# AdaLN block: multi-head attention, then windowed attention layers with gated feed-forward

A Trainium2 kernel in raw Bass, and a series of changes to it. Each change is traced through the code, then its result is given.

The kernel runs full multi-head attention over two batches of 2048 tokens, then two layers of windowed local attention and a gated GELU feed-forward, all under adaptive layer norm. Each engine has its own stream inside one block, and `phase_end` separates the phases with a drain and a barrier semaphore. In the attention loop PE writes row-maximum, turn, sum, value and output tiles into a ring of three PSUM banks, `M_BANK + r % RING`; `ring_full` counts places filled and `ring_free` counts places handed back by the vector engine. The scalar engine computes the exponentials into four `prob` buffers, Pool and the vector engine add them up, and `normalise` multiplies the raw output by the reciprocal of the sums into `oT`. Buffers of successive phases share SBUF bytes, because an allocation stack such as `att` is closed before later buffers are allocated.

## The inputs

The reference program's inputs, by name, type and shape:

~~~text
L0_attn_x: float32 [2, 2048, 256]
L0_attn_Wq: float32 [256, 1024]
L0_attn_bq: float32 [1024]
L0_attn_Wk: float32 [256, 1024]
L0_attn_bk: float32 [1024]
L0_attn_Wv: float32 [256, 1024]
L0_attn_bv: float32 [1024]
L0_attn_Wo: float32 [1024, 256]
L0_attn_bo: float32 [256]
L0_ffn_wqkv: float32 [2, 256, 1536]
L0_ffn_q_scale: float32 [2, 64]
L0_ffn_k_scale: float32 [2, 64]
L0_ffn_wo: float32 [2, 512, 256]
L0_ffn_ln_g: float32 [2, 256]
L0_ffn_ln_b: float32 [2, 256]
L0_ffn_w1: float32 [2, 256, 1364]
L0_ffn_b1: float32 [2, 1364]
L0_ffn_w2: float32 [2, 682, 256]
L0_ffn_b2: float32 [2, 256]
L0_c: float32 [2, 256]
L0_wmod: float32 [256, 1536]
~~~

## The kernel

This version passes the check below. Parts that the changes do not touch are left out, as marked.

~~~python
from contextlib import ExitStack
import numpy as np
import concourse.bass as bass
from concourse import mybir
F32 = mybir.dt.float32
F32R = mybir.dt.float32r
BF16 = mybir.dt.bfloat16
ALU = mybir.AluOpType
ACT = mybir.ActivationFunctionType
AX_X = mybir.AxisListType.X
P = 128
B, N, D = 2, 2048, 256
HALVES = D // P
T = 512
CHUNKS = N // T
EPS = 1e-5
HEADS, DH = 16, 64
PAIRS = HEADS // 2
KT = N // P
CP = CHUNKS // 2
STEPS = CP * KT
PRING = 4
SUM_DVE = (2, 5, 8, 12)
SUM_POOL = tuple(k for k in range(KT) if k not in SUM_DVE)
JOIN = -1
POOL_SEQ = SUM_POOL[1:-1] + (JOIN,) + SUM_POOL[-1:]
POOL_OPS = len(POOL_SEQ)
DVE_OPS = len(SUM_DVE)
QK_ITEMS, V_ITEMS = CHUNKS, 4
V_TILES = KT // V_ITEMS
WO_ITEMS = CHUNKS * HALVES
RING = 3
RING_MAX = KT * CHUNKS
TURN_PLACES = (2, 1)
RING_PAIR = 2 * (RING_MAX + CP) + sum(TURN_PLACES) + V_ITEMS + WO_ITEMS
RING_PRO = V_ITEMS + RING_MAX + 1
ATT_SCALE = 1.0 / np.sqrt(np.float32(DH))
LAYERS, LHEADS, WIN = 2, 8, 128
INNER = LHEADS * DH
LPAIRS = LHEADS // 2
WINDOWS = N // WIN
ALL_WINDOWS = B * WINDOWS
ALL_CHUNKS = B * CHUNKS
ITEMS = 2
SLOTS = 4
WGROUPS = WINDOWS // SLOTS
SPLIT_AT = WINDOWS - SLOTS
MASKS = 3
IH = LHEADS // ITEMS
HID = int(D * 4 * 2 / 3)
HID_TILES = [(o, min(P, HID - o)) for o in range(0, HID, P)]
HT = len(HID_TILES)
HID_LAST = HID_TILES[-1][1]
HID_COLS = HID + HT * P
QK_SCALE = 8.0
MASKED = -1.0e30
# ... lines 57 to 78 left out
def adaln_block(nc, x, Wq, bq, Wk, bk, Wv, bv, Wo, bo, wqkv, q_scale, k_scale, wo, ln_g, ln_b, w1, b1, w2, b2,
            c_in, wmod, eye, rot, masks, out):
    ctx = ExitStack()
    with ctx, nc.allow_non_contiguous_dma(reason="small per-feature vectors, a feature a partition"):
        def sb(name, shape, dt=F32, at=ctx):
            return at.enter_context(nc.sbuf_tensor(name, shape, dt))
        def sem(name):
            return ctx.enter_context(nc.semaphore(name))
# ... lines 87 to 96 left out
        gabo = sb("gabo", [P, B, HALVES])
        epst = sb("epst", [P, 1])
        exp_of_eps = sb("exp_of_eps", [P, 1])
        minus_half = sb("minus_half", [P, 1])
        bv_t = sb("bv_t", [P, PAIRS])
        norms = ExitStack()
        lnc = [sb(f"lnc{i}", [P, HALVES, T], at=norms) for i in range(2)]
        lns = [sb(f"lns{i}", [P, HALVES, T], at=norms) for i in range(2)]
        norms.close()
        wqkv_h = [sb(f"w{n}_h", [P, HALVES, T], F32R) for n in "qkv"]
        qk_sq = sb("qk_sq", [P, 2 * INNER])
        lnr = [sb(f"lnr{i}", [P, T]) for i in range(2)]
        att = ExitStack()
        hT = sb("hT", [P, HALVES, N], at=att)
        tok = [sb(f"tok{i}", [P, D], at=att) for i in range(4)]
        qhh = [sb(f"qhh{s}", [P, N], F32R, at=att) for s in range(2)]
        qlm = [sb(f"qlm{s}", [DH + 1, N], F32R, at=att) for s in range(2)]
        klh = [sb(f"klh{s}", [P, N], F32R, at=att) for s in range(2)]
        kh1 = [sb(f"kh1{s}", [DH + 1, N], F32R, at=att) for s in range(2)]
        vv = sb("vv", [P, KT, P], at=att)
        wqk_h = [sb(f"wqk{s}", [P, HALVES, P], at=att) for s in range(2)]
        wv_p = sb("wv_p", [P, HALVES, P], at=att)
        bqk_h = [sb(f"bqk{s}", [P, 1], at=att) for s in range(2)]
        wo_p = sb("wo_p", [P, D], at=att)
        prob = [sb(f"prob{i}", [P, 2 * T], at=att) for i in range(PRING)]
        acc_p = [sb(f"accp{i}", [P, 2 * T], at=att) for i in range(CP)]
        acc_d = [sb(f"accd{i}", [P, 2 * T], at=att) for i in range(CP)]
        rcp = sb("rcp", [P, T], at=att)
        o_raw = [sb(f"o_raw{i}", [P, T], at=att) for i in range(CP)]
        oT = sb("oT", [P, N], at=att)
        mx4 = sb("mx4", [P, KT, CHUNKS], at=att)
        mx1 = sb("mx1", [P, KT], at=att)
        nmx = sb("nmx", [KT, P], F32R, at=att)
        wmod_sb = hT[:, :, 0:6 * D]
        att.close()
        ffn = ExitStack()
        xf = sb("xf", [P, HALVES, B * (N + 1)], at=ffn)
        raw = ExitStack()
        wqkv_l = sb("wqkv_l", [P, HALVES, 3 * INNER], at=raw)
        raw.close()
        wqkv_low = sb("wqkv_low", [P, HALVES, 3 * INNER], F32R, at=ffn)
        wo_l = sb("wo_l", [P, LPAIRS, D], at=ffn)
        raw = ExitStack()
        w1_l = sb("w1_l", [P, HALVES, HID_COLS], at=raw)
        w2_l = sb("w2_l", [P, HT, D], at=raw)
        raw.close()
        w1_low = sb("w1_low", [P, HALVES, HID_COLS], F32R, at=ffn)
        w2_low = sb("w2_low", [P, HT, D], F32R, at=ffn)
        w1_h = sb("w1_h", [P, HALVES, HID_COLS], F32R, at=ffn)
        w2_h = sb("w2_h", [P, HT, D], F32R, at=ffn)
        vec_g = sb("vec_g", [P, HALVES], at=ffn)
        vec_b = sb("vec_b", [P, HALVES], at=ffn)
        vec_b1 = sb("vec_b1", [P, 2, HT], at=ffn)
        vec_b2 = sb("vec_b2", [P, HALVES], at=ffn)
        rot_l = sb("rot_l", [P, WINDOWS, 4, DH], at=ffn)
# ... lines 152 to 157 left out
        hc_l = [sb(f"hc_l{i}", [P, HALVES, WIN], F32R, at=both) for i in range(2)]
        qk_u = sb("qk_u", [P, 2 * INNER], at=both)
        qk_w = sb("qk_w", [P, 2 * INNER], at=both)
        ssq = sb("ssq", [P, 2 * LHEADS], at=both)
        ssc = sb("ssc", [P, 2 * LHEADS], at=both)
        rnorm = sb("rnorm", [P, 2 * LHEADS], at=both)
        k_l = sb("k_l", [P, LPAIRS, SLOTS, WIN], at=both)
        v_l = [sb(f"v_l{i}", [P, INNER], at=both) for i in range(SLOTS)]
        lp = sb("lp", [P, LHEADS, 2 * WIN], at=both)
        lpT = sb("lpT", [P, LHEADS, 2, WIN], at=both)
        lneg = sb("lneg", [P, LHEADS], at=both)
        lsum = sb("lsum", [P, LHEADS], at=both)
        lrcp = sb("lrcp", [P, LHEADS], at=both)
        oL = sb("oL", [P, LPAIRS, WIN], at=both)
        both.close()
        hn_h = [sb(f"hn_h{i}", [P, HALVES, T], F32R, at=ffn) for i in range(2)]
        hn_l = [sb(f"hn_l{i}", [P, HALVES, T], F32R, at=ffn) for i in range(2)]
        gl = [sb(f"gl{i}", [P, T], at=ffn) for i in range(2)]
        uf = [sb(f"uf{i}", [P, T], at=ffn) for i in range(2)]
        ug_h = [sb(f"ug_h{i}", [P, T], F32R, at=ffn) for i in range(3)]
        ug_l = [sb(f"ug_l{i}", [P, T], F32R, at=ffn) for i in range(3)]
        ffn.close()
        psum = ctx.enter_context(nc.psum_tensor("psum", [P, 8, T], F32))
        QK_B, V_B, OL_B, NORM_AT = 4, 6, 7, 3
        S_BANK, O_BANK, M_BANK = 0, 4, 5
        ld = sem("ld")
        cst = sem("cst")
        su_a, su_p, su_d = sem("su_a"), sem("su_p"), sem("su_d")
        bar = sem("bar")
        bar_left = sem("bar_left")
        x_in = [sem(f"x_in{i}") for i in range(4)]
        tp_full, tp_free = sem("tp_full"), sem("tp_free")
        ln_mu, ln_c, ln_sq, ln_var, ln_sd, ln_done = (sem("ln_" + s) for s in ("mu", "c", "sq", "var", "sd", "done"))
        ln_r = sem("ln_r")
        w_in = [sem(f"w_in{s}") for s in range(2)]
        wo_in, wv_in = sem("wo_in"), sem("wv_in")
        pj_full, pj_hi, pj_dup, pj_dve = sem("pj_full"), sem("pj_hi"), sem("pj_dup"), sem("pj_dve")
        ring_full, ring_free = sem("ring_full"), sem("ring_free")
        s_full, exp_done, pv_done = sem("s_full"), sem("exp_done"), sem("pv_done")
        pool_sum, dve_sum = sem("pool_sum"), sem("dve_sum")
        o_free, oT_ready = sem("o_free"), sem("oT_ready")
        mx_red, mrow = sem("mx_red"), sem("mrow")
        rcp_ok = sem("rcp_ok")
        ot_full, ot_tok = sem("ot_full"), sem("ot_tok")
        stored = [sem(f"stored{i}") for i in range(4)]
        mask_f_view = lp[:, 0:MASKS, :]
        tok_out = [lpT[:, i].rearrange("p s n -> p (s n)") for i in range(4)]
        lw_in, l1_in, msk_in, msk_ok = sem("lw_in"), sem("l1_in"), sem("msk_in"), sem("msk_ok")
        rot_ok, zp_ok = sem("rot_ok"), sem("zp_ok")
        hc_ok, qk_full, vl_full, sq_done, ss_done, rn_done = (sem(n) for n in ("hc_ok", "qk_full", "vl_full", "sq_done", "ss_done", "rn_done"))
        ru_done, rot_done, qkT_full, qkT_read, vl_read, pc_done = (sem(n) for n in ("ru_done", "rot_done", "qkT_full", "qkT_read", "vl_read", "pc_done"))
        ls_full, lneg_done, lexp_done, lrcp_done, lp_done = (sem(n) for n in ("ls_full", "lneg_done", "lexp_done", "lrcp_done", "lp_done"))
        lpT_full, lpT_read, ol_full, ol_read, lo_full, lo_read = (sem(n) for n in ("lpT_full", "lpT_read", "ol_full", "ol_read", "lo_full", "lo_read"))
        ag_full, gelu_done, ug_done, y_read = (sem(n) for n in ("ag_full", "gelu_done", "ug_done", "y_read"))
        hc_hi, wa_hi, wa_lo = sem("hc_hi"), sem("wa_hi"), sem("wa_lo")
# ... lines 213 to 218 left out
        PH_STORE = PH_L0 + 2 * LAYERS
        GROUPS = STEPS // 2
# ... lines 221 to 228 left out
        def head_order(first, last, hh):
# ... lines 230 to 233 left out
            for g in range(GROUPS):
                upto = placed[g] if maxima else 0
                done = (placed[g - 1] if g else 0) if maxima else 0
                tiles = [("max", j) for j in range(done, upto)]
                if g in outs:
                    tiles += [("out", 2 * (g - 1)), ("out", 2 * (g - 1) + 1)]
# ... lines 240 to 258 left out
        IN_RING = ("max", "turn", "sum", "out", "proj_v")
# ... lines 260 to 269 left out
        FIRST, MIDDLE, LAST = 0, 1, 2
        PLAN = [pair_plan(True, False), pair_plan(False, False), pair_plan(False, True)]
        VALUES_READ = RING_PRO - WO_ITEMS - 1
        def place(which, hh, kind):
            return [r for k, _, r in PLAN[which][hh] if k == kind][-1]
        def head_index(b, hp, hh):
            return b * HEADS + hp * 2 + hh
        def ring_base(b, hp):
            return b * (RING_PAIR * PAIRS) + hp * RING_PAIR
        OFF_S, OFF_POOL, OFF_DVE, OFF_RING = STEPS, CP * POOL_OPS, CP * DVE_OPS, RING_PAIR
        def pool_used(kt):
            return 1 if kt == SUM_POOL[0] else POOL_SEQ.index(kt) + 1
        def phase_end(eng, phase):
            eng.drain().then_inc(bar, 1)
            eng.wait_ge(bar, 5 * (phase + 1))
            eng.sem_inc(bar_left, 1)
        LW_L = 16 * 10
        def ln_mean(pe, n, src):
            pe.wait_ge(ln_c, n + 1)
            for h in range(HALVES):
                mm = pe.matmul(psum[:, 0, :], ones_ln[:], src(h), start=(h == 0), stop=(h == HALVES - 1))
            mm.then_inc(ln_mu, 1)
        def ln_variance(pe, n, par):
            pe.wait_ge(ln_sq, n + 1)
            pe.wait_ge(ln_sd, n + 1)
            for h in range(HALVES):
                mm = pe.matmul(psum[:, 1, :], ones_ln[:], lns[par][:, h, :], start=(h == 0), stop=(h == HALVES - 1))
            mm.then_inc(ln_var, 1)
        def ln_square(act, n, par):
            act.wait_ge(ln_c, n + 2)
            act.wait_ge(ln_var, n + 1)
            act.activation(lns[par][:], lnc[par][:], ACT.Square).then_inc(ln_sq, 1)
        def ln_deviation(act, n, par):
            act.wait_ge(ln_var, n + 3)
            act.wait_ge(ln_done, n + 1)
            act.activation(lnr[par][:], psum[:, 1, :], ACT.Sqrt, bias=epst[:, 0:1]).then_inc(ln_sd, 1)
        def ln_centre(dve, n, par, src):
            dve.wait_ge(ln_mu, n + 1)
            dve.wait_ge(ln_done, n + 1)
            for h in range(HALVES):
                op = dve.tensor_tensor(lnc[par][:, h, :], src(h), psum[:, 0, :], ALU.subtract)
            op.then_inc(ln_c, 1)
        def ln_inverse(dve, n, par):
            dve.wait_ge(ln_sd, n + 2)
            dve.wait_ge(ln_sq, n + 1)
            dve.reciprocal(lnr[par][:], lnr[par][:]).then_inc(ln_r, 1)
        def ln_gain(dve, n, par, gain):
            dve.wait_ge(ln_r, n * 3 + 1)
            for h in range(HALVES):
                dve.scalar_tensor_tensor(lnc[par][:, h, :], lnc[par][:, h, :], gain(h), lnr[par][:],
                                         ALU.mult, ALU.mult).then_inc(ln_r, 1)
            dve.wait_ge(ln_r, n * 3 + 3)
        def ln_scale(dve, n, par, dst, gain, shift):
            ln_inverse(dve, n, par)
            ln_gain(dve, n, par, gain)
            for h in range(HALVES):
                op = dve.tensor_scalar(dst(h), lnc[par][:, h, :], shift(h), None, ALU.add)
            op.then_inc(ln_done, 1)
        def xt(place):
            b, c = place
            return lambda h: xT[:, b, h, c * T:(c + 1) * T]
        def batch_chunks(b):
            return [(b, c) for c in range(CHUNKS)]
        LN1_N = [b * CHUNKS for b in range(B)]
        LN2_N = B * CHUNKS
        MLP_N = [LN2_N + ALL_CHUNKS * (1 + l) for l in range(LAYERS)]
        def ln_pe(pe, n0, places):
            ln_mean(pe, n0, xt(places[0]))
            for c in range(len(places)):
                if c + 1 < len(places):
                    ln_mean(pe, n0 + c + 1, xt(places[c + 1]))
                ln_variance(pe, n0 + c, c % 2)
# ... lines 342 to 353 left out
        def columns(b, t0, size, shifted=0):
            start = b * (N + 1) + t0 + (1 - shifted)
            return slice(start, start + size) if isinstance(start, int) else bass.ds(start, size)
        def window_at(b, i, r, ahead=0):
            if isinstance(i, int):
                return divmod(b * WINDOWS + i * SLOTS + r + ahead, WINDOWS)
            return b, i * SLOTS + r + ahead
        def windows_left(b, i, r):
            return ALL_WINDOWS - 1 - (b * WINDOWS + i * SLOTS + r) if isinstance(i, int) else SLOTS
        def opens_batch(b, i, r, ahead=0):
            return isinstance(i, int) and window_at(b, i, r, ahead)[1] == 0
# ... lines 365 to 376 left out
        PARTS = len(W1_PARTS) + len(W2_PARTS)
# ... lines 378 to 383 left out
        def split_part(b, i, r):
            k = b * WINDOWS + i * SLOTS + r - SPLIT_AT if isinstance(i, int) else -1
            return k if 0 <= k < PARTS else None
        @block.sync
        def _(sp):
            for dst, src in ((identf[:], eye), (bo_t[:], bo.rearrange("(m p) -> p m", p=P)),
# ... lines 390 to 394 left out
                sp.dma_start(dst, src).then_inc(ld, 16)
            sp.dma_start(prob[0][:].rearrange("p (m n) -> p m n", n=D), Wo[0:4 * P, :].rearrange("(m p) n -> p m n", p=P)).then_inc(ld, 16)
            sp.dma_start(prob[1][:].rearrange("p (m n) -> p m n", n=D), Wo[4 * P:8 * P, :].rearrange("(m p) n -> p m n", p=P)).then_inc(ld, 16)
            sp.sem_inc(mrow, 16)
            for b in range(B):
# ... lines 400 to 411 left out
                def load_wo(hp):
                    sp.dma_start(wo_p[:], Wo[bass.ds(hp * P, P), :]).then_inc(wo_in, 16)
                def load_wv(hp):
                    cols = slice(hp * P, hp * P + P) if isinstance(hp, int) else bass.ds(hp * P, P)
                    sp.dma_start(wv_p[:], Wv[:, cols].rearrange("(h p) n -> p h n", p=P)).then_inc(wv_in, 16)
                def store_max(b, hp, at, s):
                    sp.wait_ge(ring_free, OFF_RING + RING + ring_base(b, hp) + at + 1)
                    sp.dma_start(qlm[s][DH:DH + 1, :].bitcast(F32).rearrange("o (t p) -> o t p", p=P),
                                 nmx[:].bitcast(F32)).then_inc(mrow, 16)
                def free_head(b, hp, hh):
                    sp.wait_ge(pj_dup, head_index(b, hp, hh) * QK_ITEMS + QK_ITEMS)
                    sp.wait_ge(pj_dve, head_index(b, hp, hh) * QK_ITEMS + QK_ITEMS)
                def pair(b, hp, which):
                    if which != LAST:
                        sp.wait_ge(ring_full, OFF_RING + ring_base(b, hp) + VALUES_READ)
                        load_wv(hp + 1)
                        for hh in range(2):
                            free_head(b, hp, hh)
                            load_head(hp * 2 + 2 + hh, hh)
                    if which != FIRST:
                        sp.wait_ge(ring_full, OFF_RING + ring_base(b, hp) + place(which, 0, "out") + 1)
                    load_wo(hp)
                    store_max(b, hp, place(which, 0, "turn"), 1)
# ... lines 435 to 487 left out
        def _(pool):
# ... lines 489 to 496 left out
            for b in range(B):
                phase_end(pool, b * PH_B + PH_LOAD)
                phase_end(pool, b * PH_B + PH_LN1)
                def head_sums(G):
                    for cp in range(CP):
                        for i, kt in enumerate(POOL_SEQ):
                            n = G * (CP * POOL_OPS) + OFF_POOL + cp * POOL_OPS + i
                            pool.wait_ge(pool_sum, n)
                            if kt == JOIN:
                                pool.wait_ge(dve_sum, G * (CP * DVE_OPS) + OFF_DVE + (cp + 1) * DVE_OPS)
                                pool.tensor_tensor(acc_p[cp][:], acc_p[cp][:], acc_d[cp][:], ALU.add).then_inc(pool_sum, 1)
                                continue
                            pool.wait_ge(exp_done, G * STEPS + cp * KT + kt + 1)
                            first = acc_p[cp] if i else prob[SUM_POOL[0] % PRING]
                            pool.tensor_tensor(acc_p[cp][:], first[:], prob[kt % PRING][:], ALU.add).then_inc(pool_sum, 1)
                with pool.Fori(0, PAIRS) as hp:
                    for hh in range(2):
# ... lines 514 to 516 left out
            for l in range(LAYERS):
                n0 = l * ALL_WINDOWS
                def inverse_norm(n):
                    pool.wait_ge(ss_done, n * 2 + 2)
                    pool.tensor_tensor(rnorm[:], ssc[:], minus_half[:, 0:1].broadcast_to([P, 2 * LHEADS]), ALU.pow).then_inc(rn_done, 1)
                def rotate_add(n):
                    pool.wait_ge(ru_done, n * 2 + 1)
                    pool.tensor_tensor(qk_u[:], qk_u[:], qk_w[:], ALU.add).then_inc(ru_done, 1)
                def scale_probs(n, it):
                    pool.wait_ge(lrcp_done, n * ITEMS + it + 1)
                    hs = slice(it * IH, (it + 1) * IH)
                    pool.tensor_tensor(lp[:, hs, :], lp[:, hs, :], lrcp[:, hs].unsqueeze(2).broadcast_to([P, IH, 2 * WIN]), ALU.mult).then_inc(lp_done, 1)
                def pool_prologue():
                    for w in range(3):
                        inverse_norm(n0 + w)
                        rotate_add(n0 + w)
                    scale_probs(n0, 0)
                def split_low(k):
                    pool.wait_ge(w_hi, l * PARTS + k + 1)
                    pool.tensor_tensor(weight_part(k, w1_low, w2_low), weight_part(k, w1_l, w2_l), weight_part(k, w1_h, w2_h), ALU.subtract).then_inc(w_lo, 1)
# ... lines 537 to 548 left out
                def gated_low(k, t, size):
                    pool.wait_ge(ug_hi, k + 1)
                    pool.wait_ge(ug_lo, k + 2)
                    pool.tensor_tensor(ug_l[t % 3][0:size, :], uf[t % 2][0:size, :], ug_h[t % 3][0:size, :], ALU.subtract).then_inc(ug_lo, 1)
# ... lines 553 to 558 left out
        def _(act):
# ... lines 560 to 563 left out
            for b in range(B):
# ... lines 565 to 571 left out
                def project(G, s):
                    for i in range(QK_ITEMS):
# ... lines 574 to 576 left out
                        act.activation(qhh[s][0:DH, cols], ps[0:DH], ACT.Identity, bias=bqk_h[s][0:DH, 0:1])
                        act.activation(klh[s][DH:P, cols], ps[DH:P], ACT.Identity, bias=bqk_h[s][DH:P, 0:1]).then_inc(pj_hi, 1)
                        act.wait_ge(pj_hi, G * QK_ITEMS + i + 1)
                        act.activation(qhh[s][DH:P, cols], qhh[s][0:DH, cols], ACT.Copy).then_inc(pj_dup, 1)
                def exps(G):
                    for t in range(STEPS):
# ... lines 583 to 585 left out
                        if kt in SUM_DVE:
                            act.wait_ge(dve_sum, G * (CP * DVE_OPS) + OFF_DVE + cp * DVE_OPS + SUM_DVE.index(kt) + 1)
                        else:
                            act.wait_ge(pool_sum, G * (CP * POOL_OPS) + OFF_POOL + cp * POOL_OPS + pool_used(kt))
                        act.activation(prob[t % PRING][:], psum[:, S_BANK + 2 * (t % 2):S_BANK + 2 * (t % 2) + 2, :].rearrange("p a b -> p (a b)"),
                                       ACT.Exp, scale=float(ATT_SCALE)).then_inc(exp_done, 1)
                        if t == KT + 1:
                            read_out(G, 0)
                def read_out(G, cp):
                    act.wait_ge(pv_done, G * STEPS + OFF_S + (cp + 1) * KT)
                    act.wait_ge(oT_ready, G * CP + cp + 1)
                    act.activation(o_raw[cp][:], psum[:, O_BANK, :], ACT.Copy).then_inc(o_free, 1)
                project(head_index(b, 0, 0), 0)
                project(head_index(b, 0, 1), 1)
# ... lines 600 to 613 left out
                def window_high(at, par):
                    b, w = at
                    for h in range(HALVES):
                        op = act.activation(hc_h[par][:, h, :], xf[:, h, columns(b, w * WIN, WIN, shifted=h)], ACT.Copy)
                    op.then_inc(hc_hi, 1)
                def square(n):
                    act.wait_ge(qk_full, n + 1)
                    act.activation(qk_sq[:], psum[:, QK_B:QK_B + 2, :].rearrange("p a n -> p (a n)"), ACT.Square).then_inc(sq_done, 1)
                def read_turned(n, r):
                    act.wait_ge(qkT_full, n + 1)
                    qT = psum[:, QK_B, :].rearrange("p (m n) -> p m n", n=WIN)
                    act.activation(q_l[r % 2][:], qT, ACT.Copy)
                    act.activation(k_l[:, :, r % SLOTS, :], psum[:, QK_B + 1, :].rearrange("p (m n) -> p m n", n=WIN), ACT.Copy).then_inc(qkT_read, 1)
                def read_values(n, r):
                    act.wait_ge(vl_full, n + 1)
                    act.activation(v_l[r % SLOTS][:], psum[:, V_B, :], ACT.Copy).then_inc(vl_read, 1)
# ... lines 630 to 636 left out
                def read_probs(n, it):
                    act.wait_ge(lpT_full, n * ITEMS + it + 1)
                    act.activation(lpT[:, it * IH:(it + 1) * IH].rearrange("p h s n -> p (h s n)"),
                                   psum[:, 2 * it:2 * it + 2, :].rearrange("p a n -> p (a n)"), ACT.Copy).then_inc(lpT_read, 1)
                def split_high(k):
                    if k == 0:
                        act.wait_ge(l1_in, (l + 1) * (16 * 11))
                    act.activation(weight_part(k, w1_h, w2_h), weight_part(k, w1_l, w2_l), ACT.Copy).then_inc(w_hi, 1)
# ... lines 645 to 682 left out
                windows(act, act_prologue, act_window)
                phase_end(act, PH_L0 + l * 2)
                m0, q0 = l * ALL_CHUNKS, MLP_N[l]
                def act_norm(c, par):
                    ln_square(act, q0 + c, par)
                    ln_deviation(act, q0 + c, par)
                def act_chunk(c):
                    par, has_next = c % 2, c + 1 < ALL_CHUNKS
                    for t, (o, size) in enumerate(HID_TILES):
                        k = (m0 + c) * HT + t
                        act.wait_ge(ag_full, k + 1)
                        act.wait_ge(ug_done, k + 1)
                        act.activation(gl[t % 2][0:size, :], psum[0:size, 4 + t % 2, :], ACT.Gelu, bias=vec_b1[0:size, 1, t:t + 1]).then_inc(gelu_done, 1)
                        if has_next and t == NORM_AT:
                            ln_deviation(act, q0 + c + 1, 1 - par)
                        act.wait_ge(ug_done, k + 3)
                        act.wait_ge(down_done, k + 1)
                        act.activation(ug_h[t % 3][0:size, :], uf[t % 2][0:size, :], ACT.Copy).then_inc(ug_hi, 1)
                        if has_next and t == 1:
                            ln_square(act, q0 + c + 1, 1 - par)
                act_norm(0, 0)
                for c in range(ALL_CHUNKS):
                    act_chunk(c)
                phase_end(act, PH_L0 + l * 2 + 1)
            phase_end(act, PH_STORE)
        @block.vector
        def _(dve):
            dve.wait_ge(su_p, 1)
            dve.tensor_copy(mod[:], psum[:, 0, 0:12 * B].rearrange("p (j b) -> p j b", b=B)).then_inc(su_d, 1)
            dve.wait_ge(su_d, 1)
            for j0 in (2, 8):
                dve.tensor_scalar(mod[:, j0:j0 + 2, :], mod[:, j0:j0 + 2, :], 1.0, None, ALU.add).then_inc(su_d, 1)
            dve.wait_ge(ld, 16 * 8)
            dve.tensor_tensor(bo_all[:], psum[:, 1, 0:HALVES], bo_t[:], ALU.add).then_inc(su_d, 1)
            gview = mod[:].rearrange("p (g k) b -> p g k b", g=2)[:, :, 4:6, :]
            dve.tensor_scalar(gsign[:], gview, 0.0, 2.0, ALU.is_ge, ALU.mult).then_inc(su_d, 1)
            dve.scalar_tensor_tensor(gsize[:], gview, -1.0, gview, ALU.mult, ALU.max).then_inc(su_d, 1)
            dve.wait_ge(su_d, 6)
            dve.tensor_scalar(gsize[:], gsize[:], 0.25, None, ALU.max).then_inc(su_d, 1)
            dve.wait_ge(su_d, 7)
            dve.scalar_tensor_tensor(gview, gsign[:], -1.0, gsize[:], ALU.add, ALU.mult).then_inc(su_d, 1)
            dve.wait_ge(su_d, 8)
            for b in range(B):
                dve.tensor_tensor(gabo[:, b, :], mod[:, 4:6, b:b + 1].rearrange("p k o -> p (k o)"), bo_all[:], ALU.mult).then_inc(su_d, 1)
            dve.wait_ge(su_d, 8 + B)
            for s, n in ((ring_free, OFF_RING + RING), (dve_sum, OFF_DVE), (o_free, 1), (oT_ready, CP),
                         (ln_c, 1), (ln_done, 2), (ug_done, 2), (y_read, 1), (lo_read, 1)):
                dve.sem_inc(s, n)
            for b in range(B):
                phase_end(dve, b * PH_B + PH_LOAD)
                for s in range(2):
                    dve.memset(kh1[s][DH:DH + 1, :].bitcast(F32), 1.0)
                ln_dve(dve, LN1_N[b], batch_chunks(b), lambda at: lambda h: hT[:, h, at[1] * T:(at[1] + 1) * T],
                       lambda at: lambda h: mod[:, 2 + h, at[0]:at[0] + 1], lambda at: lambda h: mod[:, h, at[0]:at[0] + 1])
                for h in range(HALVES):
                    dve.tensor_scalar(xT[:, b, h, :], xT[:, b, h, :], gabo[:, b, h:h + 1], None, ALU.add)
                phase_end(dve, b * PH_B + PH_LN1)
                def proj_qk(G, s, i):
                    cols = slice(i * T, (i + 1) * T)
                    ps = psum[:, S_BANK + i % 4, :]
                    dve.wait_ge(pj_hi, G * QK_ITEMS + i + 1)
                    dve.tensor_copy(kh1[s][0:DH, cols], klh[s][DH:P, cols])
                    dve.scalar_tensor_tensor(qlm[s][0:DH, cols], ps[0:DH], bqk_h[s][0:DH, 0:1], qhh[s][0:DH, cols], ALU.add, ALU.subtract)
                    dve.scalar_tensor_tensor(klh[s][0:DH, cols], ps[DH:P], bqk_h[s][DH:P, 0:1], klh[s][DH:P, cols], ALU.add, ALU.subtract).then_inc(pj_dve, 1)
                def ring_wait(rb, i):
                    dve.wait_ge(ring_full, OFF_RING + rb + i + 1)
                    return psum[:, M_BANK + i % RING, :]
                def proj_v(rb, r, i):
                    ps = ring_wait(rb, r)
                    dve.tensor_copy(vv[:, i * V_TILES:(i + 1) * V_TILES, :], ps.rearrange("p (t d) -> p t d", d=P)).then_inc(ring_free, 1)
                def max_tile(rb, i, j):
                    ps = ring_wait(rb, i)
                    dve.tensor_reduce(mx4[:, j // CHUNKS, j % CHUNKS:j % CHUNKS + 1], ps, AX_X, ALU.max).then_inc(ring_free, 1)
                def max_all(rb, r):
                    dve.wait_ge(ring_free, OFF_RING + RING + rb + r)
                    dve.tensor_reduce(mx1[:], mx4[:], AX_X, ALU.max).then_inc(mx_red, 1)
                def max_neg(G, rb, r, places):
                    ps = ring_wait(rb, r)
                    dve.wait_ge(mrow, G * 16 + 16)
                    dve.tensor_scalar(nmx[:], ps[0:KT, 0:P], -1.0, None, ALU.mult).then_inc(ring_free, places)
                def add_sum(G, cp, j):
                    kt = SUM_DVE[j]
                    dve.wait_ge(exp_done, G * STEPS + cp * KT + kt + 1)
                    if j:
                        dve.wait_ge(dve_sum, G * (CP * DVE_OPS) + OFF_DVE + cp * DVE_OPS + j)
                        dve.tensor_tensor(acc_d[cp][:], acc_d[cp][:], prob[kt % PRING][:], ALU.add).then_inc(dve_sum, 1)
                    else:
                        dve.tensor_copy(acc_d[cp][:], prob[kt % PRING][:]).then_inc(dve_sum, 1)
                def normalise(G, rb, i, hh, cp):
                    ps = ring_wait(rb, i)
                    dve.reciprocal(rcp[:], ps).then_inc(ring_free, 1)
                    dve.wait_ge(ring_free, OFF_RING + RING + rb + i + 1)
                    dve.wait_ge(o_free, G * CP + cp + 2)
                    for j in range(2):
                        rows = slice(j * DH, (j + 1) * DH)
                        op = dve.tensor_tensor(oT[hh * DH:(hh + 1) * DH, (2 * cp + j) * T:(2 * cp + j + 1) * T],
                                               o_raw[cp][rows, :], rcp[rows, :], ALU.mult)
                    op.then_inc(oT_ready, 1)
                def out_tile(b, rb, i, j):
                    ps = ring_wait(rb, i)
                    c, m = divmod(j, HALVES)
                    xs = xT[:, b, m, c * T:(c + 1) * T]
                    dve.scalar_tensor_tensor(xs, ps, mod[:, 4 + m, b:b + 1], xs, ALU.mult, ALU.add).then_inc(ring_free, 1)
                def head(b, hp, hh, plan):
                    G, rb, s = head_index(b, hp, hh), ring_base(b, hp), hh
                    for kind, j, r in plan:
                        if kind == "max":
                            max_tile(rb, r, j)
                            if j == RING_MAX - 1:
                                max_all(rb, r + 1)
                        elif kind == "turn":
                            max_neg(G + 1, rb, r, TURN_PLACES[hh])
                        elif kind == "values":
                            cp, kt = divmod(j, KT)
                            if kt in SUM_DVE:
                                add_sum(G, cp, SUM_DVE.index(kt))
                        elif kind == "sum":
                            normalise(G, rb, r, hh, j)
                        elif kind == "proj_qk":
                            proj_qk(G + 2, s, j)
                        elif kind == "proj_v":
                            proj_v(rb, r, j)
                        elif kind == "out":
                            out_tile(b, rb, r, j)
                for i in range(QK_ITEMS):
# ... lines 808 to 812 left out
                for qt in range(KT):
                    dve.wait_ge(ring_full, OFF_RING + ring_base(b, 0) + V_ITEMS + (qt + 1) * CHUNKS)
                    dve.tensor_reduce(mx4[:, qt, :], psum[:, 4 * (qt % 2):4 * (qt % 2) + 4, :], AX_X, ALU.max).then_inc(ring_free, CHUNKS)
                max_all(ring_base(b, 0), RING_PRO - 1)
                max_neg(head_index(b, 0, 0), ring_base(b, 0), RING_PRO - 1, 1)
# ... lines 818 to 835 left out
            for l in range(LAYERS):
# ... lines 837 to 843 left out
                def rotate_start(n, w):
                    dve.wait_ge(sq_done, n + 1)
                    dve.tensor_reduce(ssq[:], qk_sq[:].rearrange("p (h d) -> p h d", d=DH), AX_X, ALU.add).then_inc(ss_done, 1)
                    dve.wait_ge(ss_done, n * 2 + 1)
                    dve.tensor_scalar(ssc[:], ssq[:], 1e-24, None, ALU.max).then_inc(ss_done, 1)
                    at = bass.ds(w, 1) if not isinstance(w, int) else slice(w, w + 1)
                    qk = psum[:, QK_B:QK_B + 2, :].rearrange("p a (h d) -> p a h d", d=DH)
# ... lines 851 to 860 left out
                def rotate_norm(n):
                    dve.wait_ge(ru_done, n * 2 + 2)
                    dve.wait_ge(rn_done, n + 1)
                    dve.tensor_tensor(qk_w[:].rearrange("p (h d) -> p h d", d=DH), qk_u[:].rearrange("p (h d) -> p h d", d=DH),
                                      rnorm[:].unsqueeze(2).broadcast_to([P, 2 * LHEADS, DH]), ALU.mult).then_inc(rot_done, 1)
                def item_max(n, it):
                    hs = slice(it * IH, (it + 1) * IH)
                    dve.wait_ge(ls_full, n * ITEMS + it + 1)
                    dve.tensor_reduce(lneg[:, hs], psum[:, 2 * it:2 * it + 2, :].rearrange("p a (h k) -> p (a h) k", k=2 * WIN), AX_X, ALU.max,
                                      negate=True).then_inc(lneg_done, 1)
                def item_rcp(n, it):
                    hs = slice(it * IH, (it + 1) * IH)
                    dve.wait_ge(lexp_done, n * ITEMS + it + 1)
                    dve.reciprocal(lrcp[:, hs], lsum[:, hs]).then_inc(lrcp_done, 1)
                def dve_prologue():
                    window_low(n0, (0, 0), 0)
# ... lines 877 to 884 left out
                    dve.tensor_tensor(rot_l[:].rearrange("p w t d -> p w (t d)"), rot_l[:].rearrange("p w t d -> p w (t d)"),
                                      scales[:].rearrange("p t d -> p (t d)").unsqueeze(1).broadcast_to([P, WINDOWS, 4 * DH]), ALU.mult).then_inc(rot_ok, 1)
                    dve.wait_ge(rot_ok, l + 1)
                    rotate_start(n0, 0)
# ... lines 889 to 896 left out
                def residual(n, at):
                    b, w = at
                    dve.wait_ge(lo_full, n + 1)
                    cols = columns(b, w * WIN, WIN)
                    dve.tensor_tensor(xf[:, :, cols], xf[:, :, cols], psum[:, OL_B, 0:HALVES * WIN].rearrange("p (h n) -> p h n", n=WIN), ALU.add).then_inc(lo_read, 1)
                def dve_window(b, i, r):
                    n, left = n0 + b * WINDOWS + i * SLOTS + r, windows_left(b, i, r)
# ... lines 904 to 923 left out
                def gain(h):
                    return vec_g[:, h:h + 1]
                def shift(h):
                    return vec_b[:, h:h + 1]
                def shifted_src(c):
                    return lambda h: xf[:, h, columns(c // CHUNKS, c % CHUNKS * T, T, shifted=h)]
# ... lines 930 to 937 left out
                def dve_mlp_prologue():
                    ln_centre(dve, q0, 0, shifted_src(0))
                    ln_inverse(dve, q0, 0)
                    ln_gain(dve, q0, 0, gain)
                    split_norm(m0, q0, 0)
                def dve_chunk(c):
                    par, has_next, m = c % 2, c + 1 < ALL_CHUNKS, m0 + c
                    for t, (o, size) in enumerate(HID_TILES):
# ... lines 946 to 950 left out
                        dve.scalar_tensor_tensor(uf[t % 2][0:size, :], psum[0:size, 2 + t % 2, :], vec_b1[0:size, 0, t:t + 1], gl[t % 2][0:size, :],
                                                 ALU.add, ALU.mult).then_inc(ug_done, 1)
                        if has_next and t == NORM_AT:
                            ln_inverse(dve, q0 + c + 1, 1 - par)
# ... lines 955 to 977 left out
        def _(pe):
# ... lines 979 to 995 left out
            for b in range(B):
# ... lines 997 to 1006 left out
                def ring_slot(rb, r):
                    pe.wait_ge(ring_free, OFF_RING + rb + r + 1)
                    return psum[:, M_BANK + r % RING, :]
                def proj_qk(G, s, i, use):
# ... lines 1011 to 1026 left out
                def max_tile(rb, r, s, j):
                    qt, c = divmod(j, CHUNKS)
                    ps = ring_slot(rb, r)
                    pe.matmul(ps, qhh[s][:, qt * P:(qt + 1) * P], klh[s][:, c * T:(c + 1) * T],
                              start=True, stop=True).then_inc(ring_full, 1)
                def turn(G, rb, r, places):
                    ps = ring_slot(rb, r)
                    pe.wait_ge(mx_red, G + 1)
                    pe.transpose(ps[0:KT, 0:P], mx1[:], identf[:]).then_inc(ring_full, places)
                def projected(G, items):
                    pe.wait_ge(pj_dup, G * QK_ITEMS + items)
                    pe.wait_ge(pj_dve, G * QK_ITEMS + items)
# ... lines 1039 to 1049 left out
                def values(G, rb, s, t):
                    cp, kt = divmod(t, KT)
                    if s == 0 and t == 0:
                        pe.wait_ge(ring_free, OFF_RING + RING + rb + VALUES_READ)
                    pe.wait_ge(exp_done, G * STEPS + t + 1)
                    if kt == 0:
                        pe.wait_ge(o_free, G * CP + cp + 1)
                    for j in range(2):
                        mm = pe.matmul(psum[j * DH:(j + 1) * DH, O_BANK, :], vv[:, kt, s * DH:(s + 1) * DH],
                                       prob[t % PRING][:, j * T:(j + 1) * T], start=(kt == 0), stop=(kt == KT - 1))
                    mm.then_inc(pv_done, 1)
                def sums(G, rb, r, cp):
                    ps = ring_slot(rb, r)
                    pe.wait_ge(pool_sum, G * (CP * POOL_OPS) + OFF_POOL + (cp + 1) * POOL_OPS)
                    for j in range(2):
                        mm = pe.matmul(ps[j * DH:(j + 1) * DH], ones[:], acc_p[cp][:, j * T:(j + 1) * T], start=True, stop=True)
                    mm.then_inc(ring_full, 1)
                def out_tile(G, rb, r, j, use):
                    c, m = divmod(j, HALVES)
                    ps = ring_slot(rb, r)
                    if j == 0:
                        pe.wait_ge(wo_in, 16 * use)
                        pe.wait_ge(oT_ready, G * CP + CP + CP)
                    pe.matmul(ps, wo_p[:, m * P:(m + 1) * P], oT[:, c * T:(c + 1) * T], start=True, stop=True).then_inc(ring_full, 1)
                def head(b, hp, hh, which):
                    G, rb, s = head_index(b, hp, hh), ring_base(b, hp), hh
# ... lines 1076 to 1109 left out
                for qt in range(KT):
                    pe.wait_ge(ring_free, OFF_RING + RING + ring_base(b, 0) + V_ITEMS + max(qt - 1, 0) * CHUNKS)
                    for c in range(CHUNKS):
                        mm = pe.matmul(psum[:, 4 * (qt % 2) + c, :], qhh[0][:, qt * P:(qt + 1) * P], klh[0][:, c * T:(c + 1) * T],
# ... lines 1114 to 1143 left out
                def project_v(n, par):
                    pe.wait_ge(vl_read, n + 1)
                    mm = project(psum[:, V_B, :], par, 2)
                    mm.then_inc(vl_full, 1)
# ... lines 1148 to 1230 left out
                def shifted_src(c):
                    return lambda h: xf[:, h, columns(c // CHUNKS, c % CHUNKS * T, T, shifted=h)]
                def pe_mlp_prologue():
                    ln_mean(pe, q0, shifted_src(0))
                    ln_variance(pe, q0, 0)
# ... lines 1236 to 1259 left out
                def pe_mlp_prologue():
                    ln_mean(pe, q0, shifted_src(0))
                    ln_variance(pe, q0, 0)
                    pe.wait_ge(w_lo, (l + 1) * PARTS)
                    up(m0, q0, 0, 0)
# ... lines 1265 to 1292 left out
_INS = ["L0_attn_x", "L0_attn_Wq", "L0_attn_bq", "L0_attn_Wk", "L0_attn_bk", "L0_attn_Wv", "L0_attn_bv", "L0_attn_Wo",
        "L0_attn_bo", "L0_ffn_wqkv", "L0_ffn_q_scale", "L0_ffn_k_scale", "L0_ffn_wo", "L0_ffn_ln_g", "L0_ffn_ln_b",
        "L0_ffn_w1", "L0_ffn_b1", "L0_ffn_w2", "L0_ffn_b2", "L0_c", "L0_wmod"]
def kernel(**inputs):
# ... lines 1297 to 1301 left out
    args = [nc.dram_tensor(n, a.shape, mybir.dt.from_np(a.dtype), kind="ExternalInput").ap() for n, a in arrays.items()]
    out = nc.dram_tensor("out", (B, N, D), F32, kind="ExternalOutput").ap()
# ... lines 1304 to 1307 left out
~~~

## The check

Each version is built for the chip and then run in the instruction-level simulator with its race detector on. The run must end, and the outputs must be finite and agree with the reference within bounds. A version can fail by a data race (a PSUM bank conflict among them), a semaphore race, a deadlock, NaN or inf, wrong values, a read of memory that it has not written, or a refusal by the build. The simulator fills memory that was never written with NaN and refuses most reads of bytes that still belong to an earlier tile.

## Change 1, to the kernel above

This one passes the check and is taken as given; a later change starts from it.

~~~diff
--- before.py
+++ after.py
@@ -182,6 +182,7 @@
         S_BANK, O_BANK, M_BANK = 0, 4, 5
         ld = sem("ld")
         cst = sem("cst")
+        zz = sem("zz")
         su_a, su_p, su_d = sem("su_a"), sem("su_p"), sem("su_d")
         bar = sem("bar")
         bar_left = sem("bar_left")
@@ -707,6 +708,9 @@
             phase_end(act, PH_STORE)
         @block.vector
         def _(dve):
+            dve.memset(acc_d[0][:], 0.0).then_inc(zz, 1)
+            dve.wait_ge(zz, 1)
+            dve.tensor_tensor_reduce(acc_d[1][:, 0:512], acc_d[0][:, 0:512], acc_d[0][:, 512:1024], 1.0, -1e30, ALU.add, ALU.max, mx4[:, 0, 0:1])
             dve.wait_ge(su_p, 1)
             dve.tensor_copy(mod[:], psum[:, 0, 0:12 * B].rearrange("p (j b) -> p j b", b=B)).then_inc(su_d, 1)
             dve.wait_ge(su_d, 1)
~~~

## Change 2, to the kernel above

~~~diff
--- before.py
+++ after.py
@@ -776,8 +776,10 @@
                     for j in range(2):
                         rows = slice(j * DH, (j + 1) * DH)
                         op = dve.tensor_tensor(oT[hh * DH:(hh + 1) * DH, (2 * cp + j) * T:(2 * cp + j + 1) * T],
-                                               o_raw[cp][rows, :], rcp[rows, :], ALU.mult)
-                    op.then_inc(oT_ready, 1)
+                                               o_raw[cp][rows, :], ps[rows, :], ALU.mult)
+                    op.then_inc(ring_free, 1)
+                    dve.wait_ge(ring_free, OFF_RING + RING + rb + i + 1)
+                    dve.sem_inc(oT_ready, 1)
                 def out_tile(b, rb, i, j):
                     ps = ring_wait(rb, i)
                     c, m = divmod(j, HALVES)
~~~

In normalise, the two products take ps[rows, :] as second operand, the last one raises ring_free, and oT_ready is raised by a sem_inc after a wait on ring_free. Two things are to be checked: whether ps[rows, :] holds the reciprocals of the sums when the products read it, and whether ring_free rises once per ring place, only after the last read of that place.

The reciprocal keeps its line, `dve.reciprocal(rcp[:], ps).then_inc(ring_free, 1)`. It writes SBUF `rcp`, while `ps` still holds what `sums` put there, the ones-matmul of `acc_p[cp]`. The products therefore multiply `o_raw[cp]` by the sums, and `rcp` goes unread. That fault would show in the outputs, which are compared after the run.

`ring_free` starts at `OFF_RING + RING` = 147 + 3, and `ring_slot` lets PE write place r at 147 + rb + r + 1. Place i + 3 uses the same bank, `M_BANK + i % RING`, and so needs 150 + rb + i + 1. The reciprocal's increment already supplies that number, ahead of the `o_free` wait and of both products; the last product then counts the place a second time.

PE may thus write this bank while a product reads it through `ps[rows, :]`, with no semaphore between the two. The Trainium skill (PSUM — Partial Sum Buffer) forbids two engines on one bank and quadrant at once. This race is met during the run, before any output is compared.

Verdict: it fails with a data race.

Result: the version failed with a data race.

~~~text
PsumBankConflict: PSUM bank conflict (core 0): PE WRITE(psum) and the earlier DVE READ(psum) both use PSUM bank 6, partitions 0-31, and nothing orders them: the earlier instruction is DVE instruction #148 and engine PE is only synchronized with DVE instructions through #147. Two engines may not access one 2048-byte PSUM bank within the same 32-partition quadrant at the same time, reads included and whether or not their bytes overlap (here partitions 0-63 on DVE and 0-127 on PE): the bank is one single-ported RAM per partition and the hardware does not arbitrate. On trn2 the NEFF runs to completion and NRT reports TRAINIUM_NC_ERROR_TYPE_PSUM_COLLISION (NRT_EXEC_COMPLETED_WITH_ERR, code 1004), a colliding read can return corrupted data and a colliding Activation or DVE write is mostly dropped; measured for every pairing of a PE write, an Activation read or write and a DVE read or write in one block, clean across quadrants and across banks. Order the two with a semaphore wait, or put them on different banks. (neuron-cc's scheduler fences such pairs, in a pass concourse does not run; Tile serializes the accesses to each PSUM bank.)
[cut]
~~~

## Change 3, to the kernel above

This one passes the check and is taken as given; a later change starts from it.

~~~diff
--- before.py
+++ after.py
@@ -770,14 +770,16 @@
                         dve.tensor_copy(acc_d[cp][:], prob[kt % PRING][:]).then_inc(dve_sum, 1)
                 def normalise(G, rb, i, hh, cp):
                     ps = ring_wait(rb, i)
-                    dve.reciprocal(rcp[:], ps).then_inc(ring_free, 1)
-                    dve.wait_ge(ring_free, OFF_RING + RING + rb + i + 1)
+                    dve.reciprocal(ps, ps).then_inc(rcp_ok, 1)
+                    dve.wait_ge(rcp_ok, G * CP + cp + 1)
                     dve.wait_ge(o_free, G * CP + cp + 2)
                     for j in range(2):
                         rows = slice(j * DH, (j + 1) * DH)
                         op = dve.tensor_tensor(oT[hh * DH:(hh + 1) * DH, (2 * cp + j) * T:(2 * cp + j + 1) * T],
-                                               o_raw[cp][rows, :], rcp[rows, :], ALU.mult)
-                    op.then_inc(oT_ready, 1)
+                                               o_raw[cp][rows, :], ps[rows, :], ALU.mult)
+                    op.then_inc(ring_free, 1)
+                    dve.wait_ge(ring_free, OFF_RING + RING + rb + i + 1)
+                    dve.sem_inc(oT_ready, 1)
                 def out_tile(b, rb, i, j):
                     ps = ring_wait(rb, i)
                     c, m = divmod(j, HALVES)
~~~

## Change 4, on top of change 3

~~~diff
--- before.py
+++ after.py
@@ -121,7 +121,6 @@
         prob = [sb(f"prob{i}", [P, 2 * T], at=att) for i in range(PRING)]
         acc_p = [sb(f"accp{i}", [P, 2 * T], at=att) for i in range(CP)]
         acc_d = [sb(f"accd{i}", [P, 2 * T], at=att) for i in range(CP)]
-        rcp = sb("rcp", [P, T], at=att)
         o_raw = [sb(f"o_raw{i}", [P, T], at=att) for i in range(CP)]
         oT = sb("oT", [P, N], at=att)
         mx4 = sb("mx4", [P, KT, CHUNKS], at=att)
~~~

The change removes the allocation of the SBUF buffer rcp from the att group, so the buffers allocated after it in that group move to lower addresses. Two things are to be checked: whether no remaining instruction or view names rcp, and whether o_raw, oT, mx4, mx1 and nmx at their new addresses share no bytes with a buffer of another group that is live at the same time.

In the version it starts from, `normalise` inverts in place with `dve.reciprocal(ps, ps).then_inc(rcp_ok, 1)` and multiplies by `ps[rows, :]`. Those are the two places where the printed kernel used the buffer. `rcp_ok` is a semaphore and `lrcp` is a buffer of its own, so neither depends on the deleted line.

`rcp` takes 512 × 4 = 2048 bytes a partition. Counted from its start, `o_raw` moves from 2048–6143 to 0–4095, `oT` from 6144–14335 to 4096–12287, and `mx4`, `mx1` and `nmx` (256 + 64 + 512 bytes) to 12288–13119. These bytes belong to `rcp`, `o_raw` and `oT` in the printed kernel, where `read_out` and `normalise` fill them in the same head loop, so a foreign buffer live there would already be overwritten.

`att.close()` precedes `ffn = ExitStack()`, so `ffn` starts at the base of `att` whatever its length, and no other group shifts. A move of 2048 bytes keeps every 4-byte element aligned.

Verdict: it passes the check.

Result: the version passed the check.

## Change 5, on top of change 1

~~~diff
--- before.py
+++ after.py
@@ -780,8 +780,10 @@
                     for j in range(2):
                         rows = slice(j * DH, (j + 1) * DH)
                         op = dve.tensor_tensor(oT[hh * DH:(hh + 1) * DH, (2 * cp + j) * T:(2 * cp + j + 1) * T],
-                                               o_raw[cp][rows, :], rcp[rows, :], ALU.mult)
-                    op.then_inc(oT_ready, 1)
+                                               o_raw[cp][rows, :], ps[rows, :], ALU.mult)
+                    op.then_inc(ring_free, 1)
+                    dve.wait_ge(ring_free, OFF_RING + RING + rb + i + 1)
+                    dve.sem_inc(oT_ready, 1)
                 def out_tile(b, rb, i, j):
                     ps = ring_wait(rb, i)
                     c, m = divmod(j, HALVES)
~~~

In normalise, the products multiply o_raw[cp] by ps[rows, :], the last product increments ring_free, and oT_ready is incremented by a separate sem_inc behind a ring_free wait. Two things are to be checked: whether the ring_free wait passes only after both products have landed in oT, with one increment per ring place, and whether ps[rows, :] contains the reciprocals of the sums at that point.

`normalise` now raises `ring_free` twice for place i: in the kept `dve.reciprocal(rcp[:], ps).then_inc(ring_free, 1)` and at the last product. `OFF_RING + RING` is 147 + 3, so in the first `normalise` the count stands at 150 + rb + i, and the reciprocal alone lifts it to 150 + rb + i + 1. Both waits on `ring_free` ask for exactly that, so the second one says nothing about the products landing in `oT`.

The same number opens `ring_slot` for place i + 3, which asks 147 + rb + (i + 3) + 1 and lies in the bank of `ps`, since `RING` is 3. PE's matmul there, such as the one in `max_tile`, can write all 128 partitions while the product on rows 0–63 reads the same bank. The Trainium skill (PSUM — Partial Sum Buffer) counts that as a bank collision.

As for `ps[rows, :]`, the reciprocals went to `rcp`, and the bank holds plain sums. Those wrong values would appear only when outputs are compared, and the unordered bank access comes during the run.

Verdict: it fails with a data race.

Result: the version failed with a data race.

~~~text
PsumBankConflict: PSUM bank conflict (core 0): PE WRITE(psum) and the earlier DVE READ(psum) both use PSUM bank 6, partitions 0-31, and nothing orders them: the earlier instruction is DVE instruction #151 and engine PE is only synchronized with DVE instructions through #150. Two engines may not access one 2048-byte PSUM bank within the same 32-partition quadrant at the same time, reads included and whether or not their bytes overlap (here partitions 0-63 on DVE and 0-127 on PE): the bank is one single-ported RAM per partition and the hardware does not arbitrate. On trn2 the NEFF runs to completion and NRT reports TRAINIUM_NC_ERROR_TYPE_PSUM_COLLISION (NRT_EXEC_COMPLETED_WITH_ERR, code 1004), a colliding read can return corrupted data and a colliding Activation or DVE write is mostly dropped; measured for every pairing of a PE write, an Activation read or write and a DVE read or write in one block, clean across quadrants and across banks. Order the two with a semaphore wait, or put them on different banks. (neuron-cc's scheduler fences such pairs, in a pass concourse does not run; Tile serializes the accesses to each PSUM bank.)
[cut]
~~~
